# A change to a kernel

A Trainium2 kernel in raw Bass for eight cores. Each change is traced through the code before it is run; then its result is given, and at the end why.

## The inputs

From the reference program:

~~~python
kernel_name = 'mk_prb_d1_jaxref_1024_4d715f'
def setup_inputs(seed: int = 0):
    np.random.seed(seed)
    _w = jnp.asarray
    def _L0_attn_setup():
        import jax, jax.numpy as jnp
        import numpy as np
        NUM_HEADS = 16
        EPS = 1e-05
        key = jax.random.key(seed)
        ks = jax.random.split(key, 9)
        B, S, D = (2, 2048, 1024)
        s = 1.0 / np.sqrt(D)
        return {'x': jax.random.normal(ks[0], (B, S, D), dtype=jnp.float32), 'Wq': jax.random.uniform(ks[1], (D, D), jnp.float32, -s, s), 'bq': jax.random.uniform(ks[2], (D,), jnp.float32, -s, s), 'Wk': jax.random.uniform(ks[3], (D, D), jnp.float32, -s, s), 'bk': jax.random.uniform(ks[4], (D,), jnp.float32, -s, s), 'Wv': jax.random.uniform(ks[5], (D, D), jnp.float32, -s, s), 'bv': jax.random.uniform(ks[6], (D,), jnp.float32, -s, s), 'Wo': jax.random.uniform(ks[7], (D, D), jnp.float32, -s, s), 'bo': jax.random.uniform(ks[8], (D,), jnp.float32, -s, s)}
    _L0_attn_in = _L0_attn_setup()
    def _L0_ffn_setup():
        import jax, jax.numpy as jnp
        import numpy as np
        LN_EPS = 1e-12
        key = jax.random.key(seed)
        ks = jax.random.split(key, 8)
        B, S, H, I, E = (4, 2048, 1024, 4096, 8)
        sH = 1.0 / np.sqrt(H)
        sI = 1.0 / np.sqrt(I)
        return {'hidden_states': jax.random.normal(ks[0], (B, S, H), dtype=jnp.float32), 'Wr': jax.random.uniform(ks[1], (E, H), jnp.float32, -sH, sH), 'W1': jax.random.uniform(ks[2], (E, H, I), jnp.float32, -sH, sH), 'b1': jax.random.uniform(ks[3], (E, I), jnp.float32, -sH, sH), 'Wo': jax.random.uniform(ks[4], (I, H), jnp.float32, -sI, sI), 'bo': jax.random.uniform(ks[5], (H,), jnp.float32, -sI, sI), 'gamma': jnp.ones((H,), jnp.float32), 'beta': jnp.zeros((H,), jnp.float32)}
    _L0_ffn_in = _L0_ffn_setup()
    _d = {
        "L0_attn_x": _L0_attn_in["x"],
        "L0_attn_Wq": _L0_attn_in["Wq"],
        "L0_attn_bq": _L0_attn_in["bq"],
        "L0_attn_Wk": _L0_attn_in["Wk"],
        "L0_attn_bk": _L0_attn_in["bk"],
        "L0_attn_Wv": _L0_attn_in["Wv"],
        "L0_attn_bv": _L0_attn_in["bv"],
        "L0_attn_Wo": _L0_attn_in["Wo"],
        "L0_attn_bo": _L0_attn_in["bo"],
        "L0_ffn_Wr": _L0_ffn_in["Wr"],
        "L0_ffn_W1": _L0_ffn_in["W1"],
        "L0_ffn_b1": _L0_ffn_in["b1"],
        "L0_ffn_Wo": _L0_ffn_in["Wo"],
        "L0_ffn_bo": _L0_ffn_in["bo"],
        "L0_ffn_gamma": _L0_ffn_in["gamma"],
        "L0_ffn_beta": _L0_ffn_in["beta"],
    }
    _x0 = _d["L0_attn_x"]
    _d["L0_attn_x"] = jax.random.normal(jax.random.fold_in(jax.random.key(seed), 1), (4, 4096, 1024), dtype=_x0.dtype)
    del _x0
    return _d
~~~

## The kernel

This version passes the check below. Parts that the changes do not touch are left out, as marked.

~~~python
import numpy as np
import ml_dtypes
from contextlib import ExitStack
import concourse.bass as bass
import concourse.mybir as mybir
from concourse.bass_utils import run_bass_kernel_spmd
F32 = mybir.dt.float32
BF16 = mybir.dt.bfloat16
I32 = mybir.dt.int32
AF = mybir.ActivationFunctionType
ALU = mybir.AluOpType
AX = mybir.AxisListType.X
BF = ml_dtypes.bfloat16
D = 1024
S = 4096
T = 2048
NE = 8
NP = 8
CAP = 288
NSLOT = NE * CAP
NBLK = NSLOT // 128
NPASS = 8
XR = 864
HR = 768
EPS1 = 1e-5
EPS3 = 1e-12
def groups_first():
    out = []
    for k in range(4):
        out.append([("Q", k), ("K", k), ("K", 4 + k), ("V", k), ("NQ", k), ("NK", k),
                    ("V", 4 + k), ("NK", 4 + k)])
    return out
def groups_fill(g):
    out = [("Q", i) for i in range(4)] + [("K", i) for i in range(8)]
    out += [("V", 0)] + [("NQ", i) for i in range(4)] + [("V", 1), ("V", 2)]
    out += [("NK", i) for i in range(4)] + [("V", 3), ("V", 4)]
    out += [("NK", i) for i in range(4, 8)] + [("V", 5), ("V", 6), ("V", 7)]
    if g == 1:
        out.append(("RT", 0))
    return out
def n_units(kind):
    return 8 if kind in ("Q", "K", "V") else 1
def base_of(g):
    return 32 * g + (1 if g >= 2 else 0)
def index_of(g):
    seq = [x for blk in groups_first() for x in blk] if g == 0 else groups_fill(g)
    return {key: base_of(g) + i for i, key in enumerate(seq)}
# ... lines 48 to 60 left out
def build():
    nc = bass.Bass("TRN2", target_bir_lowering=False)
    x_h = nc.dram_tensor("xseq", [S, D], F32, kind="ExternalInput").ap()
    wq_h = nc.dram_tensor("wq_c", [NP, 128, 1024], F32, kind="ExternalInput").ap()
    wk_h = nc.dram_tensor("wk_c", [NP, 128, 1024], F32, kind="ExternalInput").ap()
    wv_h = nc.dram_tensor("wv_c", [NP, 128, 1024], F32, kind="ExternalInput").ap()
    wo_h = nc.dram_tensor("wo_c", [128, 8 * 1024], F32, kind="ExternalInput").ap()
    wrt_h = nc.dram_tensor("wrt_c", [128, 64], F32, kind="ExternalInput").ap()
    w1_h = nc.dram_tensor("w1_c", [NE * 16, 128, 2048], F32, kind="ExternalInput").ap()
    wo2_h = nc.dram_tensor("wo2_c", [128, 32 * 1024], F32, kind="ExternalInput").ap()
    bq_h = nc.dram_tensor("bq_t", [128, 8], F32, kind="ExternalInput").ap()
    bk_h = nc.dram_tensor("bk_t", [128, 8], F32, kind="ExternalInput").ap()
    bv_h = nc.dram_tensor("bv_t", [128, 8], F32, kind="ExternalInput").ap()
    b1_h = nc.dram_tensor("b1_t", [128, 32 * 8], F32, kind="ExternalInput").ap()
    bo_h = nc.dram_tensor("bo_b", [128, D], F32, kind="ExternalInput").ap()
    bo2_h = nc.dram_tensor("bo2_b", [128, D], F32, kind="ExternalInput").ap()
    ga_h = nc.dram_tensor("ga_b", [128, D], F32, kind="ExternalInput").ap()
    be_h = nc.dram_tensor("be_b", [128, D], F32, kind="ExternalInput").ap()
    y_h = nc.dram_tensor("y", [T, D], F32, kind="ExternalOutput").ap()
    xn_scr = nc.dram_tensor("xn_scr", [T, D], BF16, kind="Internal").ap()
    xb_scr = nc.dram_tensor("xb_scr", [T, D], F32, kind="Internal").ap()
    res_scr = nc.dram_tensor("res_scr", [T, D], F32, kind="Internal").ap()
    w1bf = nc.dram_tensor("w1bf", [NE * 16, 128, 2048], BF16, kind="Internal").ap()
    perm_g = nc.dram_tensor("perm_g", [NPASS * NSLOT, 1], I32, kind="Internal").ap()
    perm_s = nc.dram_tensor("perm_s", [NPASS * NSLOT, 1], I32, kind="Internal").ap()
    idf_c = nc.inline_tensor(np.eye(128, dtype=np.float32), name="idf_c").ap()
    idb_c = nc.inline_tensor(np.eye(128, dtype=BF), name="idb_c").ap()
# ... lines 88 to 101 left out
    ctx = ExitStack()
    with ctx:
        E = ctx.enter_context
        def sb(stack, name, cols, dt):
            return stack.enter_context(nc.sbuf_tensor(name, [128, cols], dt))
# ... lines 107 to 112 left out
        bks = sb(ctx, "bks", 8, F32)
        bvs = sb(ctx, "bvs", 8, F32)
        epsA = sb(ctx, "epsA", 1, F32)
        bn = [sb(ctx, f"bn{j}", 12, F32) for j in range(2)]
        mv = [sb(ctx, f"mv{j}", 2, F32) for j in range(2)]
        sd = [sb(ctx, f"sd{j}", 1, F32) for j in range(2)]
        rs = [sb(ctx, f"rs{j}", 1, F32) for j in range(2)]
        nmr = [sb(ctx, f"nmr{j}", 1, F32) for j in range(2)]
        nta = sb(ctx, "nta", 1, F32)
        ntb = sb(ctx, "ntb", 1, F32)
# ... lines 123 to 130 left out
        npi = sb(ctx, "npi", 1, I32)
        idxg = sb(ctx, "idxg", NBLK, I32)
        idxs = sb(ctx, "idxs", NBLK, I32)
        bos = sb(ctx, "bos", D, F32)
# ... lines 135 to 137 left out
        wo2 = sb(ctx, "wo2", 32 * 1024, BF16)
# ... lines 139 to 150 left out
        xb = [sb(st_a, f"xb{j}", D, F32) for j in range(2)]
        rb = [sb(st_a, f"rb{j}", D, F32) for j in range(2)]
# ... lines 153 to 155 left out
        E(nc.sbuf_tensor("ow_region", [128, 24 * 1024], BF16))
# ... lines 157 to 181 left out
        st_b = ExitStack()
        KT = [None, None]
        QT = [None, None]
        V = [None, None]
# ... lines 186 to 194 left out
        P = [sb(st_c, f"P{j}", 1024, BF16) for j in range(4)]
# ... lines 196 to 200 left out
        st_c.close()
        st_b.close()
        st_b = ExitStack()
        hT = sb(st_b, "hT", 32 * HR, BF16)
        rt = [sb(st_b, f"rt{j}", D, F32) for j in range(4)]
        xr = [sb(st_b, f"xr{j}", D, F32) for j in range(2)]
        st_b.close()
        def ps(stack, name, cols, dt):
            return stack.enter_context(nc.psum_tensor(name, [128, cols], dt))
# ... lines 210 to 220 left out
        yp = [ps(pa, f"yp{j}", 1024, F32) for j in range(2)]
# ... lines 222 to 224 left out
        def sem(name):
            return E(nc.semaphore(name))
# ... lines 227 to 242 left out
        s_F = sem("s_F")
# ... lines 244 to 249 left out
        s_V = sem("s_V")
# ... lines 251 to 255 left out
        s_dst = sem("s_dst")
        s_fl = sem("s_fl")
        s_prm = sem("s_prm")
        s_wo = sem("s_wo")
        s_w1c = [sem(f"s_w1c{j}") for j in range(4)]
        s_wo2 = sem("s_wo2")
        s_op = sem("s_op")
        s_ob = sem("s_ob")
        s_rl = sem("s_rl")
        s_os = sem("s_os")
        s_osq = sem("s_osq")
        s_or = sem("s_or")
        s_oa = sem("s_oa")
        s_xr = [sem(f"s_xr{j}") for j in range(2)]
        s_ox = sem("s_ox")
        s_rs = [sem(f"s_rs{j}") for j in range(4)]
        s_gb = sem("s_gb")
        f_ix = sem("f_ix")
        f_g = [sem(f"f_g{j}") for j in range(4)]
        f_T = sem("f_T")
        f_X = sem("f_X")
        f_w = [sem(f"f_w{j}") for j in range(4)]
        f_Z = sem("f_Z")
        f_G = sem("f_G")
        f_Y = sem("f_Y")
        f_Ye = sem("f_Ye")
        f_xb = [sem(f"f_xb{j}") for j in range(2)]
        f_rb = [sem(f"f_rb{j}") for j in range(2)]
        f_be = sem("f_be")
        f_o = sem("f_o")
        f_sc = [sem(f"f_sc{j}") for j in range(2)]
        f_all = [f_ix, *f_g, f_T, f_X, *f_w, f_Z, f_G, f_Y, f_Ye, *f_xb, *f_rb, f_be, f_o, *f_sc]
        b_in = sem("b_in")
        b_go = sem("b_go")
        b_out = sem("b_out")
        idx = [index_of(g) for g in range(NP)]
        plans = [fill_plan(g) for g in range(NP - 1)]
        n_groups = base_of(NP)
        pos_last = {g: max(idx[g].values()) for g in range(NP)}
        def tok_col(j):
            return j
# ... lines 297 to 304 left out
        def squares_upto(g, key):
            kind, i = key
            if g == 0:
                return 3 * (i % 4) + (1 if kind == "NQ" else 2 if i < 4 else 3)
            return 12 + 3 * (g - 1) + (1 if kind == "NQ" else 2 if i < 4 else 3)
        def square_slot(g, key):
            kind, i = key
            if g == 0:
                return 0 if kind == "NQ" else 1 if i < 4 else 2
            return i % 4
        def blocks_of_step(e):
            lo = (CAP * (e - 1)) // 128 if e >= 1 else 0
            return list(range(lo, CAP * e // 128)) if e >= 1 else []
        def loads_of_step(e):
            if e + 1 >= NE:
                return []
            lo = -(-CAP * (e + 1) // 128)
            return list(range(lo, -(-CAP * (e + 2) // 128)))
# ... lines 323 to 331 left out
        def sp_ffn_lists(sy, p):
            lo = p * NSLOT
            with nc.allow_non_contiguous_dma(reason="slot lists"):
                sy.dma_start(out=idxg[:, :], in_=perm_g[bass.ds(lo, NSLOT), :].rearrange(
                    "(b p) o -> p (b o)", p=128)).then_inc(f_ix, 16)
                sy.dma_start(out=idxs[:, :], in_=perm_s[bass.ds(lo, NSLOT), :].rearrange(
                    "(b p) o -> p (b o)", p=128)).then_inc(f_ix, 16)
        def sp_ffn_weights(sy):
            for k in range(NE * 16):
                if k >= 4:
                    sy.wait_ge(f_Z, 2 * (k - 4) + 2)
                sy.dma_start(out=w1r[k % 4][:, :], in_=w1bf[k]).then_inc(f_w[k % 4], 16)
        def meet(eng):
            eng.sem_inc(b_in, 1)
            eng.wait_ge(b_go, 1)
            eng.sem_inc(b_out, 1)
        @block.sync
        def _(sy):
            for i in range(32):
                row = (i // 2) * 128 + (T if i % 2 else 0)
                if i >= 4:
                    sy.wait_ge(s_nm, i - 3)
                sy.dma_start(out=xt[i % 4][:, :], in_=x_h[row:row + 128, :]).then_inc(s_xl[i % 4], 16)
            sy.wait_ge(s_prm, 16 * 32)
            sp_ffn_lists(sy, 0)
            sy.wait_ge(s_V, 1024)
            for tt in range(2):
                sy.dma_start(out=xr[tt][:, :], in_=x_h[tt * 128:(tt + 1) * 128, :]).then_inc(s_xr[tt], 16)
            sy.wait_ge(s_O, 32)
            for j in range(4):
                sy.wait_ge(s_w1c[j], 16 * 32)
            for k in range(4):
                sy.dma_start(out=w1r[k][:, :], in_=w1bf[k]).then_inc(f_w[k], 16)
            for tt in range(2, 16):
                sy.wait_ge(s_ox, tt - 1)
                sy.dma_start(out=xr[tt % 2][:, :],
                             in_=x_h[tt * 128:(tt + 1) * 128, :]).then_inc(s_xr[tt % 2], 16)
            sy.wait_ge(s_op, 16)
            sy.dma_start(out=gas[:, :], in_=ga_h[:, :]).then_inc(s_gb, 16)
            sy.dma_start(out=bes[:, :], in_=be_h[:, :]).then_inc(s_gb, 16)
            for k in range(4, NE * 16):
                sy.wait_ge(f_Z, 2 * (k - 4) + 2)
                sy.dma_start(out=w1r[k % 4][:, :], in_=w1bf[k]).then_inc(f_w[k % 4], 16)
            sy.wait_ge(s_dst, 1)
            n = sy.value_load(npi[0:1, 0:1])
            with sy.If(n > 1):
                with sy.Fori(1, n) as p:
                    meet(sy)
                    sp_ffn_lists(sy, p)
                    sp_ffn_weights(sy)
        def gp_gather_xe(ge, b):
            if b >= 4:
                ge.wait_ge(f_T, b - 3)
            ge.indirect_dma_start(
                out=xe[b % 4][:, :], out_offset=None, in_=xn_scr[:, :],
                in_offset=bass.IndirectOffsetOnAxis(idxg[:, b:b + 1], 0)).then_inc(f_g[b % 4], 16)
        def gp_gather_rows(ge, b):
            if b >= 2:
                ge.wait_ge(f_sc[b % 2], 16 * (b // 2))
            ge.indirect_dma_start(
                out=xb[b % 2][:, :], out_offset=None, in_=xb_scr[:, :],
                in_offset=bass.IndirectOffsetOnAxis(idxg[:, b:b + 1], 0)).then_inc(f_xb[b % 2], 16)
            ge.indirect_dma_start(
                out=rb[b % 2][:, :], out_offset=None, in_=res_scr[:, :],
                in_offset=bass.IndirectOffsetOnAxis(idxg[:, b:b + 1], 0)).then_inc(f_rb[b % 2], 16)
        def gp_beta(ge, b):
            ge.wait_ge(f_rb[b % 2], 16 * (b // 2 + 1))
            ge.tensor_tensor(out=rb[b % 2][:, :], in0=rb[b % 2][:, :], in1=bes[:, :],
                             op=ALU.add).then_inc(f_be, 1)
        def gp_scatter(ge, b):
            ge.wait_ge(f_o, b + 1)
            ge.indirect_dma_start(
                out=y_h[:, :], out_offset=bass.IndirectOffsetOnAxis(idxs[:, b:b + 1], 0),
                in_=xb[b % 2][:, :], in_offset=None,
                bounds_check=T - 1, oob_is_err=False).then_inc(f_sc[b % 2], 16)
        def gp_ffn(ge, first):
            nxt = 4
            for b in range(NBLK):
                while nxt < NBLK and in_order.index(("T", nxt - 4)) < in_order.index(("Y", b)):
                    gp_gather_xe(ge, nxt)
                    nxt += 1
                    if nxt == 6:
                        break
                if b == 0:
                    if first:
                        for j in range(4):
                            ge.wait_ge(s_rs[j], 16 * 4)
                        ge.wait_ge(s_gb, 32)
                    for j in range(2):
                        gp_gather_rows(ge, j)
                    for j in range(2):
                        gp_beta(ge, j)
                    while nxt < NBLK and in_order.index(("T", nxt - 4)) < in_order.index(("Y", b)):
                        gp_gather_xe(ge, nxt)
                        nxt += 1
                gp_scatter(ge, b)
                if b + 2 < NBLK:
                    gp_gather_rows(ge, b + 2)
                    gp_beta(ge, b + 2)
            for j in range(2):
                ge.wait_ge(f_sc[j], 16 * (NBLK // 2))
        @block.gpsimd
        def _(ge):
            def load_w(g):
                ge.dma_start(out=wqkv[g % 2][:, 0:1024], in_=wq_h[g]).then_inc(s_w[g % 2], 16)
                ge.dma_start(out=wqkv[g % 2][:, 1024:2048], in_=wk_h[g]).then_inc(s_w[g % 2], 16)
                ge.dma_start(out=wqkv[g % 2][:, 2048:3072], in_=wv_h[g]).then_inc(s_w[g % 2], 16)
# ... lines 439 to 461 left out
            def cast_w1(k):
                if k >= 4:
                    ge.wait_ge(s_w1c[k % 4], 16 * (k // 4))
                ge.dma_start(out=w1bf[k], in_=w1_h[k]).then_inc(s_w1c[k % 4], 16)
            done = 0
            for g in range(NP):
# ... lines 468 to 475 left out
                if g == 1:
                    ge.wait_ge(s_dst, 1)
                    ge.wait_ge(s_fl, 32)
                    for tt in range(16):
                        for table in (perm_g, perm_s):
                            ge.indirect_dma_start(
                                out=table, out_offset=bass.IndirectOffsetOnAxis(desti[:, tt:tt + 1], 0),
                                in_=tokid[:, tt:tt + 1], in_offset=None).then_inc(s_prm, 16)
                if g == 2:
                    ge.wait_ge(s_xbs[0], 16 * 8)
                    ge.wait_ge(s_xbs[1], 16 * 8)
                    ge.wait_ge(s_rt, 16)
                    ge.dma_start(out=wo[:, :], in_=wo_h[:, :]).then_inc(s_wo, 16)
            ge.wait_ge(s_F, n_groups)
            for c in range(8):
                ge.dma_start(out=wo2[:, c * 4096:(c + 1) * 4096],
                             in_=wo2_h[:, c * 4096:(c + 1) * 4096]).then_inc(s_wo2, 16)
            ge.wait_ge(f_ix, 32)
            for j in range(2):
                ge.wait_ge(s_xns[j], 16 * 8)
            for tt in range(16):
                ge.wait_ge(s_xr[tt % 2], 16 * (tt // 2 + 1))
                ge.wait_ge(s_oa, tt + 1)
                ge.tensor_tensor(out=rt[tt % 4][:, :], in0=rt[tt % 4][:, :], in1=xr[tt % 2][:, :],
                                 op=ALU.add).then_inc(s_ox, 1)
                ge.wait_ge(s_ox, tt + 1)
                ge.dma_start(out=res_scr[tt * 128:(tt + 1) * 128, :],
                             in_=rt[tt % 4][:, :]).then_inc(s_rs[tt % 4], 16)
                if 10 <= tt < 14:
                    ge.wait_ge(s_op, 11)
                    gp_gather_xe(ge, tt - 10)
            gp_ffn(ge, True)
            n = ge.value_load(npi[0:1, 0:1])
            with ge.If(n > 1):
                with ge.Fori(1, n) as _p:
                    ge.wait_ge(b_in, 4)
                    ge.dma_reset()
                    for s in f_all:
                        ge.sem_clear(s)
# ... lines 515 to 520 left out
                    for b in range(4):
                        gp_gather_xe(ge, b)
                    gp_ffn(ge, False)
        def te_block_in(te, b):
            te.wait_ge(f_g[b % 4], 16 * (b // 4 + 1))
            if b >= 2:
                te.wait_ge(f_X, b - 1)
            for kc in range(8):
                ins = te.transpose(xp[b % 2][:, kc * 128:(kc + 1) * 128],
                                   xe[b % 4][:, kc * 128:(kc + 1) * 128], idb[:, :])
            ins.then_inc(f_T, 1)
# ... lines 532 to 547 left out
        def te_out(te, b, ic):
            if ic == 0:
                te.wait_ge(f_G, 32 * (-(-128 * (b + 1) // CAP)))
                if b >= 2:
                    te.wait_ge(f_Ye, b - 1)
            lo = ic * HR + (b * 128) % HR
            for hb in range(2):
                ins = te.matmul(yp[b % 2][:, hb * 512:(hb + 1) * 512], hT[:, lo:lo + 128],
                                wo2[:, ic * 1024 + hb * 512:ic * 1024 + (hb + 1) * 512],
                                start=(ic == 0), stop=(ic == 31))
            if ic == 31:
                ins.then_inc(f_Y, 1)
        def te_ffn(te):
            for e in range(NE):
                outs = [(b, ic) for b in blocks_of_step(e) for ic in range(32)]
                ins_b = loads_of_step(e)
                for ic in range(32):
                    te_hidden(te, e, ic)
                    if ic % 8 == 4 and ic // 8 >= 1 and ic // 8 - 1 < len(ins_b):
                        te_block_in(te, ins_b[ic // 8 - 1])
                    for b, oc in outs[ic * len(outs) // 32:(ic + 1) * len(outs) // 32]:
                        te_out(te, b, oc)
            for b in blocks_of_step(NE):
                for oc in range(32):
                    te_out(te, b, oc)
        @block.tensor
        def _(te):
            def unit(g, key, u):
                kind, i = key
                f = idx[g][key]
                bank = fb[f % 2]
                w = wqkv[g % 2]
                if u == 0 and f >= 2:
                    te.wait_ge(s_E, f - 1)
                if kind in ("Q", "K"):
                    off = 0 if kind == "Q" else 1024
                    ins = te.matmul(bank[:, :], w[:, off + u * 128:off + (u + 1) * 128],
                                    xnT[:, u * S + i * 512:u * S + (i + 1) * 512],
                                    start=(u == 0), stop=(u == 7))
                elif kind == "V":
                    j = u // 2
                    for kc in range((u % 2) * 4, (u % 2) * 4 + 4):
                        tok = (4 * i + j) * 128
                        ins = te.matmul(bank[:, j * 128:(j + 1) * 128],
                                        xnT[:, kc * S + tok:kc * S + tok + 128],
                                        w[:, 2048 + kc * 128:2048 + (kc + 1) * 128],
                                        start=(kc == 0), stop=(kc == 7))
                elif kind == "RT":
                    te.wait_ge(s_oh, 1)
                    te.matmul(bank[:, 0:128], up[:, :], oh[:, :], start=True, stop=True)
                    ins = te.matmul(bank[:, 128:256], ones[:, :], oh[:, :], start=True, stop=True)
                else:
                    te.wait_ge(s_sqr, squares_upto(g, key))
                    sl = square_slot(g, key)
                    ins = te.matmul(bank[:, :], bones[:, :], sqq[:, sl * 512:(sl + 1) * 512],
                                    start=True, stop=True)
                if u == n_units(kind) - 1:
                    ins.then_inc(s_F, 1)
# ... lines 606 to 650 left out
            def copied(f):
                if f + 1 > seen[0]:
                    te.wait_ge(s_E, f + 1)
                    seen[0] = f + 1
# ... lines 655 to 706 left out
            for tt in range(16):
# ... lines 708 to 712 left out
                for g in range(8):
                    for hb in range(2):
                        ins = te.matmul(yp[tt % 2][:, hb * 512:(hb + 1) * 512],
                                        O_u[:, tt * 1024 + g * 128:tt * 1024 + (g + 1) * 128],
                                        wo[:, g * 1024 + hb * 512:g * 1024 + (hb + 1) * 512],
                                        start=(g == 0), stop=(g == 7))
                ins.then_inc(s_op, 1)
                if tt >= 13:
                    te_block_in(te, tt - 13)
            te.wait_ge(s_wo2, 16 * 8)
            te.wait_ge(s_ob, 16)
            te_ffn(te)
            n = te.value_load(npi[0:1, 0:1])
            with te.If(n > 1):
                with te.Fori(1, n) as _p:
                    meet(te)
# ... lines 729 to 731 left out
        def se_block_in(se, b):
            se.wait_ge(f_T, b + 1)
            view = xeT[:, 0:8 * XR].rearrange("p (k r) -> p k r", r=XR)
            src = xp[b % 2][:, :].rearrange("p (k r) -> p k r", r=128)
            lo = (b * 128) % XR
            n = min(128, XR - lo)
            if n < 128:
                se.activation(out=view[:, :, 0:128 - n], in_=src[:, :, n:128], func=AF.Copy)
            se.activation(out=view[:, :, lo:lo + n], in_=src[:, :, 0:n], func=AF.Copy).then_inc(f_X, 1)
        def se_gelu(se, e, ic):
            z = e * 32 + ic
            se.wait_ge(f_Z, z + 1)
            lo = (e * CAP) % HR
            n = min(CAP, HR - lo)
            bias = b1s[:, ic * 8 + e:ic * 8 + e + 1]
            if n < CAP:
                se.activation(out=hT[:, ic * HR:ic * HR + CAP - n], in_=zp[z % 2][:, n:CAP],
                              func=AF.Gelu, bias=bias)
            se.activation(out=hT[:, ic * HR + lo:ic * HR + lo + n], in_=zp[z % 2][:, 0:n],
                          func=AF.Gelu, bias=bias).then_inc(f_G, 1)
        def se_ffn(se):
            for e in range(NE):
                ins_b = loads_of_step(e)
                for ic in range(32):
                    se_gelu(se, e, ic)
                    if ic % 8 == 4 and ic // 8 >= 1 and ic // 8 - 1 < len(ins_b):
                        se_block_in(se, ins_b[ic // 8 - 1])
        @block.scalar
        def _(se):
            for dst, src in [(idf, idf_c), (idb, idb_c), (bones, bon_c), (wrt, wrt_h), (b1s, b1_h),
                             (bqs, bq_h), (bks, bk_h), (bvs, bv_h), (bo2s, bo2_h), (up, up_c),
# ... lines 763 to 789 left out
            for n in range(1024):
# ... lines 791 to 796 left out
                se.activation(out=P[n % 4][:, :], in_=sc[n % 2][:, :], func=AF.Exp,
                              bias=negm[g % 2][:, :], scale=0.125).then_inc(s_P, 1)
            def o_apply(tt):
                se.wait_ge(s_or, tt + 1)
                se.activation(out=rt[tt % 4][:, :], in_=rt[tt % 4][:, :], func=AF.Identity,
                              bias=nmr[tt % 2][:, :], scale=rs[tt % 2][:, :]).then_inc(s_oa, 1)
            for tt in range(16):
                se.wait_ge(s_ob, tt + 1)
                se.activation(out=rt[tt % 4][:, :], in_=rt[tt % 4][:, :], func=AF.Relu).then_inc(s_rl, 1)
                if tt >= 1:
                    o_apply(tt - 1)
                se.wait_ge(s_os, tt + 1)
                se.activation(out=sd[tt % 2][:, :], in_=mv[tt % 2][:, 1:2], func=AF.Sqrt,
                              bias=epsA[:, :]).then_inc(s_osq, 1)
                if tt >= 13:
                    se_block_in(se, tt - 13)
            o_apply(15)
            se_ffn(se)
            n = se.value_load(npi[0:1, 0:1])
            with se.If(n > 1):
                with se.Fori(1, n) as _p:
                    meet(se)
# ... lines 819 to 821 left out
        def ve_ffn(ve, link):
            for b in range(NBLK):
                j = b % 2
                ve.wait_ge(f_Y, b + 1)
                ve.wait_ge(f_xb[j], 16 * (b // 2 + 1))
                ve.tensor_tensor(out=xb[j][:, :], in0=yp[j][:, :], in1=xb[j][:, :],
                                 op=ALU.add).then_inc(f_Ye, 1)
                ve.wait_ge(f_Ye, b + 1)
                ve.bn_stats(out=bn[j][:, 0:6], in_=xb[j][:, 0:512])
                link(ve.bn_stats(out=bn[j][:, 6:12], in_=xb[j][:, 512:1024]))
                link(ve.bn_aggr(out=mv[j][:, :], in_=bn[j][:, :].rearrange("p (c s) -> p c s", s=6)))
                link(ve.tensor_scalar(out=sd[j][:, :], in0=mv[j][:, 1:2], scalar1=EPS3, scalar2=None,
                                      op0=ALU.add))
                link(ve.tensor_scalar(out=rs[j][:, :].bitcast(I32), in0=sd[j][:, :].bitcast(I32),
                                      scalar1=-0.5, scalar2=1597463007.0, op0=ALU.mult, op1=ALU.add))
                for _ in range(3):
                    link(ve.scalar_tensor_tensor(out=nta[:, :], in0=rs[j][:, :], scalar=sd[j][:, :],
                                                 in1=rs[j][:, :], op0=ALU.mult, op1=ALU.mult))
                    link(ve.tensor_scalar(out=ntb[:, :], in0=nta[:, :], scalar1=-0.5, scalar2=1.5,
                                          op0=ALU.mult, op1=ALU.add))
                    link(ve.tensor_tensor(out=rs[j][:, :], in0=rs[j][:, :], in1=ntb[:, :], op=ALU.mult))
                link(ve.scalar_tensor_tensor(out=xb[j][:, :], in0=xb[j][:, :], scalar=mv[j][:, 0:1],
                                             in1=gas[:, :], op0=ALU.subtract, op1=ALU.mult))
                ve.wait_ge(f_be, b + 1)
                ve.scalar_tensor_tensor(out=xb[j][:, :], in0=xb[j][:, :], scalar=rs[j][:, :],
                                        in1=rb[j][:, :], op0=ALU.mult, op1=ALU.add).then_inc(f_o, 1)
        @block.vector
        def _(ve):
            chain = [0]
            def link(ins):
                ins.then_inc(s_d, 1)
                chain[0] += 1
                ve.wait_ge(s_d, chain[0])
# ... lines 855 to 875 left out
            def square(src, lo, hi, slot):
                ve.tensor_tensor(out=sqq[:, slot * 512:slot * 512 + hi - lo], in0=src[:, lo:hi],
                                 in1=src[:, lo:hi], op=ALU.mult).then_inc(s_sqr, 1)
            def bound(g):
# ... lines 880 to 891 left out
                ve.tensor_scalar(out=negm[g % 2][:, :], in0=msi[:, :].bitcast(F32), scalar1=-0.13125,
                                 scalar2=None, op0=ALU.mult).then_inc(s_ng, 1)
            ve.memset(epsA[:, :], EPS1)
            ve.wait_ge(s_cst, 16 * 15)
            first = groups_first()
            def prologue(key):
                kind, i = key
                copy_out(0, key)
                f = idx[0][key]
                if kind in ("Q", "K"):
                    ve.wait_ge(s_E, f + 1)
                    slot = 0 if kind == "Q" else 1 if i < 4 else 2
                    square(QT[0] if kind == "Q" else KT[0], i * 512, (i + 1) * 512, slot)
# ... lines 905 to 990 left out
            def drain(q):
                ve.wait_ge(s_VA, q + 1)
                if q >= 1:
                    ve.wait_ge(s_O, q)
                ve.tensor_copy(out=stA[:, :], in_=acc[0][:, :]).then_inc(s_cp, 1)
                ve.wait_ge(s_V, 32 * (q + 1))
                ve.tensor_copy(out=stB[:, :], in_=acc[1][:, :]).then_inc(s_cp, 1)
# ... lines 998 to 1054 left out
            def o_scale(tt):
                ve.wait_ge(s_osq, tt + 1)
                link(ve.reciprocal(out=rs[tt % 2][:, :], in_=sd[tt % 2][:, :]))
                ve.scalar_tensor_tensor(out=nmr[tt % 2][:, :], in0=mv[tt % 2][:, 0:1], scalar=-1.0,
                                        in1=rs[tt % 2][:, :], op0=ALU.mult, op1=ALU.mult).then_inc(s_or, 1)
            for tt in range(16):
                ve.wait_ge(s_op, tt + 1)
                if tt >= 4:
                    ve.wait_ge(s_rs[tt % 4], 16 * (tt // 4))
                ve.tensor_tensor(out=rt[tt % 4][:, :], in0=yp[tt % 2][:, :], in1=bos[:, :],
                                 op=ALU.add).then_inc(s_ob, 1)
                if tt >= 1:
                    if tt >= 3:
                        ve.wait_ge(s_oa, tt - 2)
                    o_scale(tt - 1)
                ve.wait_ge(s_rl, tt + 1)
                ve.bn_stats(out=bn[tt % 2][:, 0:6], in_=rt[tt % 4][:, 0:512])
                link(ve.bn_stats(out=bn[tt % 2][:, 6:12], in_=rt[tt % 4][:, 512:1024]))
                ve.bn_aggr(out=mv[tt % 2][:, :],
                           in_=bn[tt % 2][:, :].rearrange("p (c s) -> p c s", s=6)).then_inc(s_os, 1)
            ve.wait_ge(s_oa, 14)
            o_scale(15)
            ve.wait_ge(s_gb, 32)
            ve.wait_ge(s_oa, 16)
            ve_ffn(ve, link)
            n = ve.value_load(npi[0:1, 0:1])
            with ve.If(n > 1):
                with ve.Fori(1, n) as _p:
                    meet(ve)
# ... lines 1084 to 1087 left out
_NC_CACHE = {}
def _get_nc():
    if "nc" not in _NC_CACHE:
        _NC_CACHE["nc"] = build()
    return _NC_CACHE["nc"]
def kernel(L0_attn_x, L0_attn_Wq, L0_attn_bq, L0_attn_Wk, L0_attn_bk,
# ... lines 1094 to 1104 left out
    Wo2 = f(L0_ffn_Wo, dtype=np.float32)
    def qkv_lay(W):
        return np.ascontiguousarray(
            W.reshape(8, 128, 8, 128).transpose(2, 1, 0, 3).reshape(8, 128, 1024))
    def per_partition(b):
        return np.ascontiguousarray(f(b, dtype=np.float32).reshape(8, 128).T)
    def rows(b):
        return np.ascontiguousarray(np.broadcast_to(f(b, dtype=np.float32).reshape(1, D), (128, D)))
# ... lines 1113 to 1116 left out
    w1_c = np.ascontiguousarray(
        W1.reshape(8, 8, 128, 16, 256).transpose(0, 3, 2, 1, 4).reshape(128, 128, 2048))
    wo2_c = np.ascontiguousarray(
        Wo2.reshape(32, 128, 1024).transpose(1, 0, 2).reshape(128, 32768))
    b1_t = np.ascontiguousarray(
        f(L0_ffn_b1, dtype=np.float32).T.reshape(32, 128, 8).transpose(1, 0, 2).reshape(128, 256))
    shared = dict(wq_c=qkv_lay(Wq), wk_c=qkv_lay(Wk), wv_c=qkv_lay(Wv), wo_c=wo_c, wrt_c=wrt_c,
# ... lines 1124 to 1146 left out
~~~

## The check

Each version is built for the chip and then run in the instruction-level simulator with its race detector on. The run must end, and the outputs must be finite and agree with the reference within bounds. A version can fail by a data race, a semaphore race, a deadlock, NaN or inf, wrong values, a read of memory that it has not written, or a refusal by the build. The simulator fills memory that was never written with NaN and refuses most reads of bytes that still belong to an earlier tile.

## Change 1, to the kernel above

~~~diff
--- before.py
+++ after.py
@@ -67,7 +67,7 @@
     wo_h = nc.dram_tensor("wo_c", [128, 8 * 1024], F32, kind="ExternalInput").ap()
     wrt_h = nc.dram_tensor("wrt_c", [128, 64], F32, kind="ExternalInput").ap()
     w1_h = nc.dram_tensor("w1_c", [NE * 16, 128, 2048], F32, kind="ExternalInput").ap()
-    wo2_h = nc.dram_tensor("wo2_c", [128, 32 * 1024], F32, kind="ExternalInput").ap()
+    wo2_h = nc.dram_tensor("wo2_c", [8, 128, 4096], F32, kind="ExternalInput").ap()
     bq_h = nc.dram_tensor("bq_t", [128, 8], F32, kind="ExternalInput").ap()
     bk_h = nc.dram_tensor("bk_t", [128, 8], F32, kind="ExternalInput").ap()
     bv_h = nc.dram_tensor("bv_t", [128, 8], F32, kind="ExternalInput").ap()
@@ -81,6 +81,7 @@
     xb_scr = nc.dram_tensor("xb_scr", [T, D], F32, kind="Internal").ap()
     res_scr = nc.dram_tensor("res_scr", [T, D], F32, kind="Internal").ap()
     w1bf = nc.dram_tensor("w1bf", [NE * 16, 128, 2048], BF16, kind="Internal").ap()
+    wo2bf = nc.dram_tensor("wo2bf", [8, 128, 4096], BF16, kind="Internal").ap()
     perm_g = nc.dram_tensor("perm_g", [NPASS * NSLOT, 1], I32, kind="Internal").ap()
     perm_s = nc.dram_tensor("perm_s", [NPASS * NSLOT, 1], I32, kind="Internal").ap()
     idf_c = nc.inline_tensor(np.eye(128, dtype=np.float32), name="idf_c").ap()
@@ -113,6 +114,7 @@
         bks = sb(ctx, "bks", 8, F32)
         bvs = sb(ctx, "bvs", 8, F32)
         epsA = sb(ctx, "epsA", 1, F32)
+        epsC = sb(ctx, "epsC", 1, F32)
         bn = [sb(ctx, f"bn{j}", 12, F32) for j in range(2)]
         mv = [sb(ctx, f"mv{j}", 2, F32) for j in range(2)]
         sd = [sb(ctx, f"sd{j}", 1, F32) for j in range(2)]
@@ -201,9 +203,12 @@
         st_c.close()
         st_b.close()
         st_b = ExitStack()
+        rt = [sb(st_b, f"rt{j}", D, F32) for j in range(16)]
+        st_b.close()
+        st_b = ExitStack()
         hT = sb(st_b, "hT", 32 * HR, BF16)
-        rt = [sb(st_b, f"rt{j}", D, F32) for j in range(4)]
-        xr = [sb(st_b, f"xr{j}", D, F32) for j in range(2)]
+        sb(st_b, "rt_tail", 8 * 1024, BF16)
+        xg = [sb(st_b, f"xg{j}", D, F32) for j in range(2)]
         st_b.close()
         def ps(stack, name, cols, dt):
             return stack.enter_context(nc.psum_tensor(name, [128, cols], dt))
@@ -258,6 +263,7 @@
         s_prm = sem("s_prm")
         s_wo = sem("s_wo")
         s_w1c = [sem(f"s_w1c{j}") for j in range(4)]
+        s_wo2c = sem("s_wo2c")
         s_wo2 = sem("s_wo2")
         s_op = sem("s_op")
         s_ob = sem("s_ob")
@@ -266,9 +272,7 @@
         s_osq = sem("s_osq")
         s_or = sem("s_or")
         s_oa = sem("s_oa")
-        s_xr = [sem(f"s_xr{j}") for j in range(2)]
-        s_ox = sem("s_ox")
-        s_rs = [sem(f"s_rs{j}") for j in range(4)]
+        s_rs = sem("s_rs")
         s_gb = sem("s_gb")
         f_ix = sem("f_ix")
         f_g = [sem(f"f_g{j}") for j in range(4)]
@@ -281,10 +285,15 @@
         f_Ye = sem("f_Ye")
         f_xb = [sem(f"f_xb{j}") for j in range(2)]
         f_rb = [sem(f"f_rb{j}") for j in range(2)]
+        f_xg = [sem(f"f_xg{j}") for j in range(2)]
+        f_xa = sem("f_xa")
         f_be = sem("f_be")
+        f_vs = sem("f_vs")
+        f_sq = sem("f_sq")
         f_o = sem("f_o")
         f_sc = [sem(f"f_sc{j}") for j in range(2)]
-        f_all = [f_ix, *f_g, f_T, f_X, *f_w, f_Z, f_G, f_Y, f_Ye, *f_xb, *f_rb, f_be, f_o, *f_sc]
+        f_all = [f_ix, *f_g, f_T, f_X, *f_w, f_Z, f_G, f_Y, f_Ye, *f_xb, *f_rb, *f_xg, f_xa,
+                 f_be, f_vs, f_sq, f_o, *f_sc]
         b_in = sem("b_in")
         b_go = sem("b_go")
         b_out = sem("b_out")
@@ -352,28 +361,28 @@
                 if i >= 4:
                     sy.wait_ge(s_nm, i - 3)
                 sy.dma_start(out=xt[i % 4][:, :], in_=x_h[row:row + 128, :]).then_inc(s_xl[i % 4], 16)
+            sy.wait_ge(s_dst, 1)
+            n = sy.value_load(npi[0:1, 0:1])
             sy.wait_ge(s_prm, 16 * 32)
             sp_ffn_lists(sy, 0)
-            sy.wait_ge(s_V, 1024)
-            for tt in range(2):
-                sy.dma_start(out=xr[tt][:, :], in_=x_h[tt * 128:(tt + 1) * 128, :]).then_inc(s_xr[tt], 16)
+            sy.wait_ge(s_F, n_groups)
+            sy.wait_ge(s_wo2c, 16 * 8)
+            for c in range(8):
+                sy.dma_start(out=wo2[:, c * 4096:(c + 1) * 4096], in_=wo2bf[c]).then_inc(s_wo2, 16)
             sy.wait_ge(s_O, 32)
             for j in range(4):
                 sy.wait_ge(s_w1c[j], 16 * 32)
             for k in range(4):
                 sy.dma_start(out=w1r[k][:, :], in_=w1bf[k]).then_inc(f_w[k], 16)
-            for tt in range(2, 16):
-                sy.wait_ge(s_ox, tt - 1)
-                sy.dma_start(out=xr[tt % 2][:, :],
-                             in_=x_h[tt * 128:(tt + 1) * 128, :]).then_inc(s_xr[tt % 2], 16)
+            for tt in range(16):
+                sy.wait_ge(s_oa, tt + 1)
+                sy.dma_start(out=res_scr[tt * 128:(tt + 1) * 128, :], in_=rt[tt][:, :]).then_inc(s_rs, 16)
             sy.wait_ge(s_op, 16)
             sy.dma_start(out=gas[:, :], in_=ga_h[:, :]).then_inc(s_gb, 16)
             sy.dma_start(out=bes[:, :], in_=be_h[:, :]).then_inc(s_gb, 16)
             for k in range(4, NE * 16):
                 sy.wait_ge(f_Z, 2 * (k - 4) + 2)
                 sy.dma_start(out=w1r[k % 4][:, :], in_=w1bf[k]).then_inc(f_w[k % 4], 16)
-            sy.wait_ge(s_dst, 1)
-            n = sy.value_load(npi[0:1, 0:1])
             with sy.If(n > 1):
                 with sy.Fori(1, n) as p:
                     meet(sy)
@@ -394,8 +403,15 @@
             ge.indirect_dma_start(
                 out=rb[b % 2][:, :], out_offset=None, in_=res_scr[:, :],
                 in_offset=bass.IndirectOffsetOnAxis(idxg[:, b:b + 1], 0)).then_inc(f_rb[b % 2], 16)
+            ge.indirect_dma_start(
+                out=xg[b % 2][:, :], out_offset=None, in_=x_h[0:T, :],
+                in_offset=bass.IndirectOffsetOnAxis(idxg[:, b:b + 1], 0)).then_inc(f_xg[b % 2], 16)
         def gp_beta(ge, b):
             ge.wait_ge(f_rb[b % 2], 16 * (b // 2 + 1))
+            ge.wait_ge(f_xg[b % 2], 16 * (b // 2 + 1))
+            ge.tensor_tensor(out=rb[b % 2][:, :], in0=rb[b % 2][:, :], in1=xg[b % 2][:, :],
+                             op=ALU.add).then_inc(f_xa, 1)
+            ge.wait_ge(f_xa, b + 1)
             ge.tensor_tensor(out=rb[b % 2][:, :], in0=rb[b % 2][:, :], in1=bes[:, :],
                              op=ALU.add).then_inc(f_be, 1)
         def gp_scatter(ge, b):
@@ -414,8 +430,7 @@
                         break
                 if b == 0:
                     if first:
-                        for j in range(4):
-                            ge.wait_ge(s_rs[j], 16 * 4)
+                        ge.wait_ge(s_rs, 16 * 16)
                         ge.wait_ge(s_gb, 32)
                     for j in range(2):
                         gp_gather_rows(ge, j)
@@ -428,8 +443,6 @@
                 if b + 2 < NBLK:
                     gp_gather_rows(ge, b + 2)
                     gp_beta(ge, b + 2)
-            for j in range(2):
-                ge.wait_ge(f_sc[j], 16 * (NBLK // 2))
         @block.gpsimd
         def _(ge):
             def load_w(g):
@@ -481,33 +494,26 @@
                             ge.indirect_dma_start(
                                 out=table, out_offset=bass.IndirectOffsetOnAxis(desti[:, tt:tt + 1], 0),
                                 in_=tokid[:, tt:tt + 1], in_offset=None).then_inc(s_prm, 16)
+                if g == 3:
+                    for c in range(8):
+                        ge.dma_start(out=wo2bf[c], in_=wo2_h[c]).then_inc(s_wo2c, 16)
                 if g == 2:
                     ge.wait_ge(s_xbs[0], 16 * 8)
                     ge.wait_ge(s_xbs[1], 16 * 8)
                     ge.wait_ge(s_rt, 16)
                     ge.dma_start(out=wo[:, :], in_=wo_h[:, :]).then_inc(s_wo, 16)
-            ge.wait_ge(s_F, n_groups)
-            for c in range(8):
-                ge.dma_start(out=wo2[:, c * 4096:(c + 1) * 4096],
-                             in_=wo2_h[:, c * 4096:(c + 1) * 4096]).then_inc(s_wo2, 16)
+            n = ge.value_load(npi[0:1, 0:1])
             ge.wait_ge(f_ix, 32)
             for j in range(2):
                 ge.wait_ge(s_xns[j], 16 * 8)
-            for tt in range(16):
-                ge.wait_ge(s_xr[tt % 2], 16 * (tt // 2 + 1))
-                ge.wait_ge(s_oa, tt + 1)
-                ge.tensor_tensor(out=rt[tt % 4][:, :], in0=rt[tt % 4][:, :], in1=xr[tt % 2][:, :],
-                                 op=ALU.add).then_inc(s_ox, 1)
-                ge.wait_ge(s_ox, tt + 1)
-                ge.dma_start(out=res_scr[tt * 128:(tt + 1) * 128, :],
-                             in_=rt[tt % 4][:, :]).then_inc(s_rs[tt % 4], 16)
-                if 10 <= tt < 14:
-                    ge.wait_ge(s_op, 11)
-                    gp_gather_xe(ge, tt - 10)
+            ge.wait_ge(s_op, 11)
+            for b in range(4):
+                gp_gather_xe(ge, b)
             gp_ffn(ge, True)
-            n = ge.value_load(npi[0:1, 0:1])
             with ge.If(n > 1):
                 with ge.Fori(1, n) as _p:
+                    for j in range(2):
+                        ge.wait_ge(f_sc[j], 16 * (NBLK // 2))
                     ge.wait_ge(b_in, 4)
                     ge.dma_reset()
                     for s in f_all:
@@ -521,6 +527,8 @@
                     for b in range(4):
                         gp_gather_xe(ge, b)
                     gp_ffn(ge, False)
+            for j in range(2):
+                ge.wait_ge(f_sc[j], 16 * (NBLK // 2))
         def te_block_in(te, b):
             te.wait_ge(f_g[b % 4], 16 * (b // 4 + 1))
             if b >= 2:
@@ -567,9 +575,18 @@
                         te_block_in(te, ins_b[ic // 8 - 1])
                     for b, oc in outs[ic * len(outs) // 32:(ic + 1) * len(outs) // 32]:
                         te_out(te, b, oc)
-            for b in blocks_of_step(NE):
+            for b in blocks_of_step(NE)[:-1]:
                 for oc in range(32):
                     te_out(te, b, oc)
+            b = NBLK - 1
+            te.wait_ge(f_Ye, b - 1)
+            for hb in range(2):
+                for ic in range(32):
+                    lo = ic * HR + (b * 128) % HR
+                    ins = te.matmul(yp[b % 2][:, hb * 512:(hb + 1) * 512], hT[:, lo:lo + 128],
+                                    wo2[:, ic * 1024 + hb * 512:ic * 1024 + (hb + 1) * 512],
+                                    start=(ic == 0), stop=(ic == 31))
+                ins.then_inc(f_Y, 1)
         @block.tensor
         def _(te):
             def unit(g, key, u):
@@ -719,10 +736,10 @@
                 ins.then_inc(s_op, 1)
                 if tt >= 13:
                     te_block_in(te, tt - 13)
+            n = te.value_load(npi[0:1, 0:1])
             te.wait_ge(s_wo2, 16 * 8)
             te.wait_ge(s_ob, 16)
             te_ffn(te)
-            n = te.value_load(npi[0:1, 0:1])
             with te.If(n > 1):
                 with te.Fori(1, n) as _p:
                     meet(te)
@@ -756,6 +773,11 @@
                     se_gelu(se, e, ic)
                     if ic % 8 == 4 and ic // 8 >= 1 and ic // 8 - 1 < len(ins_b):
                         se_block_in(se, ins_b[ic // 8 - 1])
+            for k in range(3):
+                j = (NBLK - 3 + k) % 2
+                se.wait_ge(f_vs, k + 1)
+                se.activation(out=sd[j][:, :], in_=mv[j][:, 1:2], func=AF.Sqrt,
+                              bias=epsC[:, :]).then_inc(f_sq, 1)
         @block.scalar
         def _(se):
             for dst, src in [(idf, idf_c), (idb, idb_c), (bones, bon_c), (wrt, wrt_h), (b1s, b1_h),
@@ -798,11 +820,11 @@
                               bias=negm[g % 2][:, :], scale=0.125).then_inc(s_P, 1)
             def o_apply(tt):
                 se.wait_ge(s_or, tt + 1)
-                se.activation(out=rt[tt % 4][:, :], in_=rt[tt % 4][:, :], func=AF.Identity,
+                se.activation(out=rt[tt][:, :], in_=rt[tt][:, :], func=AF.Identity,
                               bias=nmr[tt % 2][:, :], scale=rs[tt % 2][:, :]).then_inc(s_oa, 1)
             for tt in range(16):
                 se.wait_ge(s_ob, tt + 1)
-                se.activation(out=rt[tt % 4][:, :], in_=rt[tt % 4][:, :], func=AF.Relu).then_inc(s_rl, 1)
+                se.activation(out=rt[tt][:, :], in_=rt[tt][:, :], func=AF.Relu).then_inc(s_rl, 1)
                 if tt >= 1:
                     o_apply(tt - 1)
                 se.wait_ge(s_os, tt + 1)
@@ -811,8 +833,8 @@
                 if tt >= 13:
                     se_block_in(se, tt - 13)
             o_apply(15)
+            n = se.value_load(npi[0:1, 0:1])
             se_ffn(se)
-            n = se.value_load(npi[0:1, 0:1])
             with se.If(n > 1):
                 with se.Fori(1, n) as _p:
                     meet(se)
@@ -822,26 +844,42 @@
         def ve_ffn(ve, link):
             for b in range(NBLK):
                 j = b % 2
-                ve.wait_ge(f_Y, b + 1)
+                last = b == NBLK - 1
                 ve.wait_ge(f_xb[j], 16 * (b // 2 + 1))
-                ve.tensor_tensor(out=xb[j][:, :], in0=yp[j][:, :], in1=xb[j][:, :],
-                                 op=ALU.add).then_inc(f_Ye, 1)
-                ve.wait_ge(f_Ye, b + 1)
-                ve.bn_stats(out=bn[j][:, 0:6], in_=xb[j][:, 0:512])
-                link(ve.bn_stats(out=bn[j][:, 6:12], in_=xb[j][:, 512:1024]))
-                link(ve.bn_aggr(out=mv[j][:, :], in_=bn[j][:, :].rearrange("p (c s) -> p c s", s=6)))
-                link(ve.tensor_scalar(out=sd[j][:, :], in0=mv[j][:, 1:2], scalar1=EPS3, scalar2=None,
-                                      op0=ALU.add))
-                link(ve.tensor_scalar(out=rs[j][:, :].bitcast(I32), in0=sd[j][:, :].bitcast(I32),
-                                      scalar1=-0.5, scalar2=1597463007.0, op0=ALU.mult, op1=ALU.add))
-                for _ in range(3):
-                    link(ve.scalar_tensor_tensor(out=nta[:, :], in0=rs[j][:, :], scalar=sd[j][:, :],
-                                                 in1=rs[j][:, :], op0=ALU.mult, op1=ALU.mult))
-                    link(ve.tensor_scalar(out=ntb[:, :], in0=nta[:, :], scalar1=-0.5, scalar2=1.5,
-                                          op0=ALU.mult, op1=ALU.add))
-                    link(ve.tensor_tensor(out=rs[j][:, :], in0=rs[j][:, :], in1=ntb[:, :], op=ALU.mult))
+                if b >= 2:
+                    ve.wait_ge(f_o, b - 1)
+                for h in range(2):
+                    lo = h * 512
+                    if last or h == 0:
+                        ve.wait_ge(f_Y, b + 1 + (h if last else 0))
+                        hi = lo + 512 if last else 1024
+                        ins = ve.tensor_tensor(out=xb[j][:, lo:hi], in0=yp[j][:, lo:hi],
+                                               in1=xb[j][:, lo:hi], op=ALU.add)
+                        ins.then_inc(f_Ye, 1)
+                        ve.wait_ge(f_Ye, b + 1 + (h if last else 0))
+                    link(ve.bn_stats(out=bn[j][:, h * 6:h * 6 + 6], in_=xb[j][:, lo:lo + 512]))
+                ins = ve.bn_aggr(out=mv[j][:, :], in_=bn[j][:, :].rearrange("p (c s) -> p c s", s=6))
+                if b >= NBLK - 3:
+                    k = b - (NBLK - 3)
+                    ins.then_inc(f_vs, 1)
+                    ve.wait_ge(f_vs, k + 1)
+                else:
+                    link(ins)
+                    link(ve.tensor_scalar(out=sd[j][:, :], in0=mv[j][:, 1:2], scalar1=EPS3, scalar2=None,
+                                          op0=ALU.add))
+                    link(ve.tensor_scalar(out=rs[j][:, :].bitcast(I32), in0=sd[j][:, :].bitcast(I32),
+                                          scalar1=-0.5, scalar2=1597463007.0, op0=ALU.mult, op1=ALU.add))
+                    for _ in range(3):
+                        link(ve.scalar_tensor_tensor(out=nta[:, :], in0=rs[j][:, :], scalar=sd[j][:, :],
+                                                     in1=rs[j][:, :], op0=ALU.mult, op1=ALU.mult))
+                        link(ve.tensor_scalar(out=ntb[:, :], in0=nta[:, :], scalar1=-0.5, scalar2=1.5,
+                                              op0=ALU.mult, op1=ALU.add))
+                        link(ve.tensor_tensor(out=rs[j][:, :], in0=rs[j][:, :], in1=ntb[:, :], op=ALU.mult))
                 link(ve.scalar_tensor_tensor(out=xb[j][:, :], in0=xb[j][:, :], scalar=mv[j][:, 0:1],
                                              in1=gas[:, :], op0=ALU.subtract, op1=ALU.mult))
+                if b >= NBLK - 3:
+                    ve.wait_ge(f_sq, k + 1)
+                    link(ve.reciprocal(out=rs[j][:, :], in_=sd[j][:, :]))
                 ve.wait_ge(f_be, b + 1)
                 ve.scalar_tensor_tensor(out=xb[j][:, :], in0=xb[j][:, :], scalar=rs[j][:, :],
                                         in1=rb[j][:, :], op0=ALU.mult, op1=ALU.add).then_inc(f_o, 1)
@@ -892,6 +930,7 @@
                 ve.tensor_scalar(out=negm[g % 2][:, :], in0=msi[:, :].bitcast(F32), scalar1=-0.13125,
                                  scalar2=None, op0=ALU.mult).then_inc(s_ng, 1)
             ve.memset(epsA[:, :], EPS1)
+            ve.memset(epsC[:, :], EPS3)
             ve.wait_ge(s_cst, 16 * 15)
             first = groups_first()
             def prologue(key):
@@ -1059,25 +1098,23 @@
                                         in1=rs[tt % 2][:, :], op0=ALU.mult, op1=ALU.mult).then_inc(s_or, 1)
             for tt in range(16):
                 ve.wait_ge(s_op, tt + 1)
-                if tt >= 4:
-                    ve.wait_ge(s_rs[tt % 4], 16 * (tt // 4))
-                ve.tensor_tensor(out=rt[tt % 4][:, :], in0=yp[tt % 2][:, :], in1=bos[:, :],
+                ve.tensor_tensor(out=rt[tt][:, :], in0=yp[tt % 2][:, :], in1=bos[:, :],
                                  op=ALU.add).then_inc(s_ob, 1)
                 if tt >= 1:
                     if tt >= 3:
                         ve.wait_ge(s_oa, tt - 2)
                     o_scale(tt - 1)
                 ve.wait_ge(s_rl, tt + 1)
-                ve.bn_stats(out=bn[tt % 2][:, 0:6], in_=rt[tt % 4][:, 0:512])
-                link(ve.bn_stats(out=bn[tt % 2][:, 6:12], in_=rt[tt % 4][:, 512:1024]))
+                ve.bn_stats(out=bn[tt % 2][:, 0:6], in_=rt[tt][:, 0:512])
+                link(ve.bn_stats(out=bn[tt % 2][:, 6:12], in_=rt[tt][:, 512:1024]))
                 ve.bn_aggr(out=mv[tt % 2][:, :],
                            in_=bn[tt % 2][:, :].rearrange("p (c s) -> p c s", s=6)).then_inc(s_os, 1)
             ve.wait_ge(s_oa, 14)
             o_scale(15)
             ve.wait_ge(s_gb, 32)
             ve.wait_ge(s_oa, 16)
+            n = ve.value_load(npi[0:1, 0:1])
             ve_ffn(ve, link)
-            n = ve.value_load(npi[0:1, 0:1])
             with ve.If(n > 1):
                 with ve.Fori(1, n) as _p:
                     meet(ve)
@@ -1117,7 +1154,7 @@
     w1_c = np.ascontiguousarray(
         W1.reshape(8, 8, 128, 16, 256).transpose(0, 3, 2, 1, 4).reshape(128, 128, 2048))
     wo2_c = np.ascontiguousarray(
-        Wo2.reshape(32, 128, 1024).transpose(1, 0, 2).reshape(128, 32768))
+        Wo2.reshape(8, 4, 128, 1024).transpose(0, 2, 1, 3).reshape(8, 128, 4096))
     b1_t = np.ascontiguousarray(
         f(L0_ffn_b1, dtype=np.float32).T.reshape(32, 128, 8).transpose(1, 0, 2).reshape(128, 256))
     shared = dict(wq_c=qkv_lay(Wq), wk_c=qkv_lay(Wk), wv_c=qkv_lay(Wv), wo_c=wo_c, wrt_c=wrt_c,
~~~

### Trace

1. The diff, hunk by hunk.
 - `wo2_h` becomes [8,128,4096]; new DRAM `wo2bf`; new `epsC` (one F32 column).
 - `rt` grows from 4 to 16 tiles in its own stack, which is closed; then `hT`, `rt_tail` and `xg[2]` are placed from the same base; `xr` goes.
 - Semaphores: new `s_wo2c`, `f_xg`, `f_xa`, `f_vs`, `f_sq`; `s_rs` becomes one semaphore; `s_xr` and `s_ox` go; `f_all` is extended.
 - SP: `value_load` earlier, `wo2` loads from `wo2bf`, `rt` stores to `res_scr`.
 - GpSimd: `xg` gathers, an extra add in `gp_beta`, one `s_rs` wait, `f_sc` waits moved, `wo2bf` casts, the residual loop removed.
 - PE: last block ordered by half. ACT: three Sqrts. DVE: `ve_ffn` rewritten, `rt[tt]`, `s_rs` waits removed. Host: `wo2_c` layout.

2. Space. The old second stack is 49152 + 4·4096 + 2·4096 = 73728 bytes. The new one is 49152 + 16384 + 8192 = 73728; the `rt` stack is 65536. Only `epsC` adds bytes, 4 before padding. Growth is negligible.

3. `wo2`. Host: `wo2_c[c][p, q*1024+n]` is Wo2 row (4c+q)·128+p, and PE reads `wo2[:, ic*1024+...]` with ic = 4c+q, so the layouts agree. Eight casts at g == 3 raise `s_wo2c` to 128, and SP waits `16 * 8`, the full total. SP also keeps `sy.wait_ge(s_F, n_groups)`, the wait GpSimd had before writing that region. PE waits `s_wo2` at 128. Casting goes on the GpSimd queue, as the Trainium skill's DMA page requires, and SP moves BF16 to BF16. Closed.

4. Does the xe gather lose a needed wait? It keeps `f_ix` 32, `s_xns` and `s_op` 11; the `s_oa` waits are gone. `xe`'s placement is left out. `s_op` covers PE's reads of early `O_u`, and no printed line gives `xe` a DVE or ACT tenant. This stays with the left-out lines.

5. Residual arithmetic. Formerly `res_scr` held rt + x; now it holds rt, and `gp_beta` adds `xg`, gathered from `x_h[0:T, :]` by the same `idxg`, then `bes`. The sum is the same. For b = 0, `f_rb[0]` 16 and `f_xg[0]` 16 precede the first add; `f_xa` 1 precedes the second. Reuse of `xg[0]` by block 2 is issued after `gp_scatter(0)` waits `f_o` 1, which DVE raises after `f_be` 1, which follows the first add. For b = 17, `f_xa` reaches 18. Both operands are SBUF, legal for GpSimd. Closed by `ge.wait_ge(f_o, b + 1)`.

6. Last output block. `blocks_of_step(8)` is 15, 16, 17; the loop does 15 and 16, and block 16 waits `f_G` for 32·ceil(2176/288) = 256, so block 17 has all hidden units. It waits `f_Ye` 16, which means blocks through 15 left `yp[1]`. `f_Y` becomes 18 after hb = 0 and 19 after hb = 1; DVE waits 18 then 19. Columns 0:512 and 512:1024 are 2 KiB each; the tile spans two banks, so DVE reads one while PE writes the other. Consistent.

7. Sqrt handoff. ACT's k = 0, 1, 2 use j = 1, 0, 1, matching b = 15, 16, 17. DVE raises `f_vs` after `bn_aggr`, and ACT raises `f_sq` after Sqrt. DVE waits `f_sq` k+1 before the reciprocal. Block 15 already needs `f_G` 256, so all gelus precede these Sqrts and no cycle forms. `sd[1]` is rewritten at k = 2 only after the linked reciprocal of block 15. `epsC` is written by the early DVE memset, long before any `f_vs`. Closed.

8. Loop-end waits. The `f_sc` waits move to the head of the `Fori` body before the clears, and after the `If`. `f_sc[j]` reaches 144 per pass, so each pass's scatters finish before a clear. New per-pass semaphores are in `f_all`. Closed.

9. `rt` against attention buffers. `rt[0]` is first written by DVE after `s_op` 1, and PE's matmuls complete in program order, so earlier PE readers of the old tenants are finished. Lines 708 to 712 and the other tenants' readers are left out.

10. `rt` against `hT`. `hT` spans bytes 0 to 49151 from the base, which is `rt[0]` to `rt[11]`; `rt_tail` covers `rt[12]` to `rt[15]`. SP reads them by `sy.dma_start(out=res_scr[...], in_=rt[tt][:, :]).then_inc(s_rs, 16)`. ACT's first gelu, e = 0, ic = 0, writes `hT[:, 0:288]`, bytes 0 to 575 of `rt[0]`. ic = 7 writes bytes 10752 to 11327, inside `rt[2]`; ic = 31 starts at 47616, inside `rt[11]`. Does ACT wait until the stores have read?

11. Search for that wait. `se_gelu` waits only `f_Z`. ACT's `s_oa` precedes the store, so it gives no order after it. The sole printed wait is GpSimd's `ge.wait_ge(s_rs, 16 * 16)`. It precedes the row gathers, but xe gathers 0 to 3 come before it, and the first expert's 288 rows are blocks 0 to 2. `te_hidden` is left out, but being unchanged it was written when `s_rs` was a list, so a plain wait on the new semaphore cannot be there.

12. Could the weight loads carry the order? Chunks k = 0 to 3 are issued before the `rt` stores and feed ic 0 to 7. Their `f_w` says nothing about those stores. Chunks k ≥ 4 follow on SP; the Trainium skill's DMA page says that within one engine's queue a later completion means the earlier one finished reading, but ic 0 to 7 do not depend on them. `s_gb` is waited by DVE and GpSimd, and feeds neither PE's first hidden groups nor ACT's first gelus by any printed line. So the reads of `rt[0]` to `rt[2]` and the gelu writes are unordered.

13. Does elapsed time close it? The store of `rt[0]` is issued once `s_oa` is 1, and gelu starts after `o_apply(15)`; in practice the read is probably over. No semaphore says so. In the old layout `hT` and `rt` were disjoint, so this hazard is new.

14. Weighing. The handoffs in steps 3 and 5 to 8 close on named waits. Step 10's write after an unordered DMA read stands on every schedule as a missing order, though the bytes probably survive. The expected result is a report of a data race on the `rt`/`hT` bytes between an SP store and an ACT gelu. A pass remains possible if left-out lines order them or only overlap in time is reported.

Verdict before the run: it fails with a data race (chance of passing: 24 in 100).

### Result

The version failed with a data race.

~~~text
RaceCondition: Single-core race (core 0)
WRITE(hT) without proper synchronization with prior op READ(rt0) that updates s_rs to 16, but this WRITE only waited on s_rs >= 0. The prior op is SDMA packets on HWDGE queue of SP (qSPDynamicHW) engines 0,1,2,3,4,5,6,7,8,9,10,11,12,13,14,15 (#46 on engine 0).
Prior Instruction I-132 :  SP DMACopy out=[dt.float32@res_scr_set:[[1024, 128], [1, 1024]]] in=[dt.float32@rt0_set:[[1024, 128], [1, 1024]]] queue=qSPDynamicHW mode=Copy oob_is_err=True cce_op=AluOpType.bypass single_packet=False ant_dge_precooked=True  update:S[s_rs]+=16
Current Instruction I-23217 : ACT Activation out=[dt.bfloat16@hT_set:[[24576, 128], [1, 288]]] in=[dt.float32@zp0_set:[[512, 128], [1, 288]], dt.float32@b1s_set:[[256, 128], [1, 1]], 1, 0] func=ActivationFunctionType.Gelu  update:S[f_G]++1
~~~

## Trying a fix

Steps 10 and 11 found this fault: I-132 is SP's store of `rt0`, I-23217 the first Gelu into `hT`, and `s_rs >= 0` is the missing wait. ACT needs all 256 counts, because later gelus reach `rt[11]`; waiting before the first-pass `se_ffn` covers every one.

~~~diff
--- before.py
+++ after.py
@@ -834,4 +834,5 @@
                     se_block_in(se, tt - 13)
             o_apply(15)
+            se.wait_ge(s_rs, 16 * 16)
             n = se.value_load(npi[0:1, 0:1])
             se_ffn(se)
~~~

Sixteen stores add 16 each, so 256 means every read of `rt` has ended before the first gelu. No deadlock follows: the stores need `s_oa` up to 16, and ACT raises the last count in `o_apply(15)`, before the new wait. Later passes store no `rt`. `xg` starts past `rt[15]`, so it meets none of these reads. The remaining risk is a second fault at left-out placements, such as `xe`, or in the rewritten tail; the printed handoffs there close. Chance of passing: 86 in 100.

The patched version passed the check.

The run confirms that one wait of ACT on `s_rs` removes the report; the patched version was not run on a chip. It cures the fault. "ACT needs all 256 counts, because later gelus reach `rt[11]`" gives the wrong reason: twelve stores, 192 counts, lie under `hT`. On the shared semaphore later stores could help to fill 192, so 192 is not enough; 256 covers all sixteen. That gives up overlap of gelus with four harmless stores. The forecast left `xe`'s placement open.

## Why change 1 failed

The deciding rule is the Trainium skill's DMA page: only the full completion increment says that a transfer is done. With sixteen stores on one semaphore, 16 counts per store do not name the first ones as done, since later stores also add counts; their full total of 256 does. ACT's `f_Z` carries no such count, and the `s_oa` that it raises itself comes before the store.

In the kernel before change 1 `hT`, `rt` and `xr` shared one stack and were disjoint.

On a chip the write is equally unordered; a late store would send gelu values to `res_scr`. Real hazard, though timing may usually hide it; not run.

The trace in hindsight. The verdict before the run was right. Steps 10 to 12 decided it and hold: the overlap in bytes, then the search for a wait on `s_rs`. The pair foreseen is the reported one. Steps 4 and 9 rested on left-out lines; the patched version keeps both parts and the check reported nothing there. Step 11 inferred the unseen `te_hidden` from its being unchanged.

To carry over. When a change lets a new buffer share bytes with one that a DMA still reads, look first on the engine that first writes the new buffer for a wait on that DMA's full count, and then for a chain of waits that leads from such a wait on another engine to that write. The full count is the full total of every transfer that can raise the semaphore before the wait passes, leaving out any issued only behind a wait for that total, or of the overlapping ones alone if they have their own.
